# A change to a kernel

A Trainium2 kernel in raw Bass for eight cores. Each change is traced through the code before it is run; then its result is given, and at the end why.

## The inputs

From the reference program:

~~~python
kernel_name = 'mk_seq_postln_d1_jaxref_4096_993f40'
def setup_inputs(seed: int = 0):
    np.random.seed(seed)
    _w = jnp.asarray
    def _L0_attn_setup():
        import jax, jax.numpy as jnp
        import numpy as np
        import math
        HIDDEN = 4096
        N_HEADS = 32
        N_KV_HEADS = 8
        HEAD_DIM = HIDDEN // N_HEADS
        GROUPS = N_HEADS // N_KV_HEADS
        ROPE_THETA = 10000.0
        TOKEN_BUDGET = 128
        INIT_BUDGET = 128
        RECENT_BUDGET = 128
        CHUNK = 16
        B, S = (1, 2048)
        def _rotate_half(x):
            x1, x2 = jnp.split(x, 2, axis=-1)
            return jnp.concatenate([-x2, x1], axis=-1)
        def _rope(seq_len, dtype):
            inv_freq = 1.0 / ROPE_THETA ** (jnp.arange(0, HEAD_DIM, 2, dtype=jnp.float32) / HEAD_DIM)
            freqs = jnp.arange(seq_len, dtype=jnp.float32)[:, None] * inv_freq[None, :]
            emb = jnp.concatenate([freqs, freqs], axis=-1)
            return (jnp.cos(emb).astype(dtype), jnp.sin(emb).astype(dtype))
        key = jax.random.key(seed)
        ks = jax.random.split(key, 5)
        sc = 0.02
        return {'hidden_states': jax.random.normal(ks[0], (B, S, HIDDEN), dtype=jnp.float32), 'wq': jax.random.normal(ks[1], (N_HEADS * HEAD_DIM, HIDDEN), dtype=jnp.float32) * sc, 'wk': jax.random.normal(ks[2], (N_KV_HEADS * HEAD_DIM, HIDDEN), dtype=jnp.float32) * sc, 'wv': jax.random.normal(ks[3], (N_KV_HEADS * HEAD_DIM, HIDDEN), dtype=jnp.float32) * sc, 'wo': jax.random.normal(ks[4], (HIDDEN, N_HEADS * HEAD_DIM), dtype=jnp.float32) * sc}
    _L0_attn_in = _L0_attn_setup()
    def _L0_ffn_setup():
        import jax, jax.numpy as jnp
        import numpy as np
        BATCH, SEQ, D = (2, 2048, 4096)
        K, TOPK, RANK = (64, 16, 16)
        ALPHA = 32.0
        SCALING = ALPHA / RANK
        key = jax.random.key(seed)
        k1, k2, k3, k4 = jax.random.split(key, 4)
        x = jax.random.normal(k1, (BATCH, SEQ, D), dtype=jnp.float32)
        A = jax.random.normal(k2, (K, RANK, D), dtype=jnp.float32) * 0.02
        B = jax.random.normal(k3, (K, D, RANK), dtype=jnp.float32) * 0.02
        Wr = jax.random.normal(k4, (K, D), dtype=jnp.float32) * 0.02
        return {'x': x, 'A': A, 'B': B, 'Wr': Wr}
    _L0_ffn_in = _L0_ffn_setup()
    _d = {
        "L0_attn_hidden_states": _L0_attn_in["hidden_states"],
        "L0_attn_wq": _L0_attn_in["wq"],
        "L0_attn_wk": _L0_attn_in["wk"],
        "L0_attn_wv": _L0_attn_in["wv"],
        "L0_attn_wo": _L0_attn_in["wo"],
        "L0_ffn_A": _L0_ffn_in["A"],
        "L0_ffn_B": _L0_ffn_in["B"],
        "L0_ffn_Wr": _L0_ffn_in["Wr"],
    }
    _x0 = _d["L0_attn_hidden_states"]
    _d["L0_attn_hidden_states"] = jax.random.normal(jax.random.fold_in(jax.random.key(seed), 1), (4, 2048, 4096), dtype=_x0.dtype)
    del _x0
    return _d
~~~

## The kernel

This version passes the check below. Parts that the changes do not touch are left out, as marked.

~~~python
import numpy as np
import contextlib
import concourse.bass as bass
import concourse.mybir as mybir
from concourse.bass_utils import run_bass_kernel_spmd
F32 = mybir.dt.float32
BF16 = mybir.dt.bfloat16
AF = mybir.ActivationFunctionType
ALU = mybir.AluOpType
AX = mybir.AxisListType
NEG = -1e30
D = 4096
HD = 128
NH = 32
NKV = 8
S = 2048
NUNIT = 8
OWN = 1024
SCALE = 1.0 / float(np.sqrt(HD))
ORDER = [7, 0, 6, 1, 5, 2, 4, 3]
NSTEP = NH * NUNIT
def _unit(n):
    return ORDER[n % NUNIT]
def _halves(i):
    return [min(1024, 256 * (i + 1) - 1024 * a) for a in range(1 if i < 4 else 2)]
def _mids(i):
    if i == 0:
        return []
    return [(0, 2 * i)] if i <= 4 else [(0, 8), (8, 2 * i - 8)]
def _sums(counts):
    return [0] + np.cumsum(counts).tolist()
HALF = _sums([len(_halves(_unit(n))) for n in range(NSTEP)])
PIECE_STEP = [n for n in range(NSTEP) for w in _halves(_unit(n))]
MULT = _sums([len(_mids(_unit(n))) for n in range(NSTEP)])
MASKED = _sums([1 if _unit(n) else 0 for n in range(NSTEP)])
def _items(q):
    return [("K", 0)] + [("Q", 0)] * (q % 2) + [("K", 1)] + [("V", x) for x in range(4)]
ITEMS = [(q, kind, x) for q in range(4) for kind, x in _items(q)]
NFIRST = len(ITEMS)
FIRST_ROPES = [item for item in ITEMS if item[1] != "V"]
FIRST_BANK = {("K", 0): 0, ("K", 1): 1, ("Q", 0): 2, ("V", 0): 4, ("V", 1): 5, ("V", 2): 6, ("V", 3): 7}
def _jobs():
    jobs = []
    for g in range(NKV):
        if g > 1:
            jobs += [("K", g, q, 6 * g) for q in range(4)]
        if g > 0:
            jobs += [("V", g, q, 6 * g + 1) for q in range(4)]
        for x in range(4):
            if g or x:
                jobs += [("Q", 4 * g + x, hf, 6 * g + 2 + x) for hf in range(2)]
    return jobs
JOBS = _jobs()
ROPES = [len(FIRST_ROPES) + k for k in _sums([1 if kind != "V" else 0 for kind, g, x, b in JOBS])]
VALS = _sums([1 if kind == "V" else 0 for kind, g, x, b in JOBS])
NBLOCK = 48
RING = [b for b in range(4, NBLOCK) if b != 6]
BLOCK_END = {b: j for j, (kind, g, x, b) in enumerate(JOBS)}
Q_READY = {g: ROPES[j + 1] for j, (kind, g, x, b) in enumerate(JOBS) if kind == "Q" and x == 1}
Q_READY[0] = len(FIRST_ROPES)
PER_HEAD = [4, 3, 3, 3] + [4] * (NH - 4)
NEAR_LAST = [FIRST_ROPES.index((q, "K", 1)) for q in range(4)] + [
    ROPES[j] for j, (kind, g, x, b) in enumerate(JOBS) if kind == "K"]
def _near(kind, g, x):
    return x if g < 2 else 4 * (g - 1) + x
def _count(kind):
    return 128 if kind == "V" else 32
FEED_SHARE = {7: 5.0, 0: 1.7, 6: 4.2, 1: 2.5, 5: 3.8, 2: 2.9, 4: 3.4, 3: 3.3}
def _plan():
# ... lines 70 to 73 left out
    tail = False
    for n in range(NSTEP + 3):
        row = [0, 0]
        if n < NSTEP:
            jobs_here = PER_HEAD[n // NUNIT]
            for p in range(2):
                target += jobs_here * FEED_SHARE[_unit(n)] / total / 2
                while j < len(JOBS) and j + m / _count(JOBS[j][0]) < target - 1e-6:
                    if m == _count(JOBS[j][0]) // 2 and j > 0:
                        rots[j - 1] = (n, p)
                    m += 1
                    row[p] += 1
                    if m == _count(JOBS[j][0]):
                        ends[j] = (n, p)
                        j, m = j + 1, 0
                if j == len(JOBS) and not tail and ends[j - 1] < (n, p):
                    rots[j - 1] = (n, p)
                    row[p] += 1
                    tail = True
        feed.append(row)
    return feed, ends, rots
FEED, JOB_END, ROT_AT = _plan()
LAST_JOB = JOB_END[len(JOBS) - 1][0]
NSPILL = 28
PART_FROM = 243
def _part_plan():
    feed, ends = [[0, 0] for n in range(NSTEP + 3)], {}
    slots = range(PART_FROM, NSTEP)
    total = sum(FEED_SHARE[_unit(n)] for n in slots)
    target, done = 0.0, 0
    for n in slots:
        for p in range(2):
            target += FEED_SHARE[_unit(n)] / total / 2
            upto = min(NUNIT * NSPILL, int(round(target * NUNIT * NSPILL)))
            for k in range(done, upto):
                if k % NSPILL == NSPILL - 1:
                    ends[k // NSPILL] = (n, p)
            feed[n][p] = upto - done
            done = upto
    return feed, ends
PART_FEED, PART_END = _part_plan()
def _jobs_at(table, n, p, kinds):
    return [j for j in range(len(JOBS)) if table[j] == (n, p) and JOBS[j][0] in kinds]
def _transposes():
    order = [("x", u, g) for u in (0, 1) for g in range(4)]
    for u in range(NUNIT):
        order += [("x", u + 2, g) for g in range(4) if u + 2 < NUNIT]
        if u:
            order.append(("h", u - 1, 0))
    order.append(("h", NUNIT - 1, 0))
    return {key: k for k, key in enumerate(order)}
TT = _transposes()
class Tensors:
    pass
def _drams(nc):
    t = Tensors()
    din = lambda n, sh, dt=F32: nc.dram_tensor(n, sh, dt, kind="ExternalInput").ap()
    t.xo = din("xo", [OWN, D])
    t.xk = din("xk", [4, 128, 32 * 512])
    t.wall = din("wall", [NBLOCK, 128, 32 * 128])
    t.wop = din("wop", [32, 128, 8 * 512])
    t.ap = din("ap", [8, 128, 4 * 1024])
    t.wrp = din("wrp", [128, 32 * 64])
    t.bp = din("bp", [8, 128, D])
    t.ownp = din("ownp", [HD, 2, OWN])
    t.nearp = din("nearp", [4, HD, 2, 256])
    t.cneg0 = din("cneg0", [128, 128], BF16)
    t.cneg = din("cneg", [128, 128], BF16)
    t.tri = din("tri", [128, 128], BF16)
    t.initm = din("initm", [128, 128], BF16)
    t.ident = din("ident", [128, 128], BF16)
    t.rotPT = din("rotPT", [128, 128], BF16)
    t.y = nc.dram_tensor("y", [OWN, D], F32, kind="ExternalOutput").ap()
    t.oscr = nc.dram_tensor("oscr", [128, NUNIT, NH, 128], BF16, kind="Internal").ap()
    t.x1scr = nc.dram_tensor("x1scr", [OWN, D], F32, kind="Internal").ap()
    t.abscr = nc.dram_tensor("abscr", [16, 128, D], BF16, kind="Internal").ap()
    return t
def _allocate(nc, t):
    keep = contextlib.ExitStack()
    sb = lambda n, sh, dt: keep.enter_context(nc.sbuf_tensor(n, sh, dt))
    t.identb = sb("identb", [128, 128], BF16)
    with contextlib.ExitStack() as s:
        sb = lambda n, sh, dt: s.enter_context(nc.sbuf_tensor(n, sh, dt))
# ... lines 157 to 159 left out
        with contextlib.ExitStack() as a:
            a.enter_context(nc.sbuf_tensor("V0skip", [128, 16, 130], BF16))
            t.wq1b = a.enter_context(nc.sbuf_tensor("wq1b", [128, 16 * 128], BF16))
        t.V = [sb(f"V{j}", [128, 16, 130], BF16) for j in range(2)]
        t.Q = [sb(f"Q{j}", [128, OWN], BF16) for j in range(2)]
        with contextlib.ExitStack() as a:
            t.wq1a = a.enter_context(nc.sbuf_tensor("wq1a", [128, 16 * 128], BF16))
        t.Q += [sb("Q2", [128, OWN], BF16)]
        t.OT = sb("OT", [128, NUNIT, 128], BF16)
        t.tab = sb("tab", [HD, 2, 6, 256], F32)
        with contextlib.ExitStack() as a:
            t.wq0 = a.enter_context(nc.sbuf_tensor("wq0", [128, 32 * 128], BF16))
            t.wk1 = a.enter_context(nc.sbuf_tensor("wk1", [128, 32 * 128], BF16))
        t.E = [sb(f"E{j}", [128, 1024], BF16) for j in range(4)]
        t.PT = [sb(f"PT{j}", [128, 8, 128], BF16) for j in range(4)]
        t.Osb = [sb(f"Osb{j}", [128, OWN], BF16) for j in range(2)]
        t.kb = sb("kb", [128, 512], BF16)
        t.m1 = sb("m1", [128, 512], F32)
        t.cneg0b = sb("cneg0b", [128, 128], BF16)
        t.cnegb = sb("cnegb", [128, 128], BF16)
        t.trib = sb("trib", [128, 128], BF16)
        t.initb = sb("initb", [128, 128], BF16)
        t.rotb = sb("rotb", [128, 128], BF16)
        t.Cm = sb("Cm", [128, 128], F32)
        t.M01 = sb("M01", [128, 128], BF16)
        t.wm = sb("wm", [128, 128], BF16)
        t.t8 = sb("t8", [128, 8], F32)
        t.ngm = [sb(f"ngm{j}", [128, 1], F32) for j in range(2)]
        t.rz = [sb(f"rz{j}", [128, 1], F32) for j in range(2)]
    with contextlib.ExitStack() as s:
        t.pS = [s.enter_context(nc.psum_tensor(f"pS{j}", [128, 1024], F32)) for j in range(2)]
        t.pp = [s.enter_context(nc.psum_tensor(f"pp{j}", [128, 512], F32)) for j in range(2)]
        t.po = [s.enter_context(nc.psum_tensor(f"po{j}", [128, 512], F32)) for j in range(2)]
    with contextlib.ExitStack() as s:
        t.ps = [s.enter_context(nc.psum_tensor(f"ps{j}", [128, 512], F32)) for j in range(8)]
    with contextlib.ExitStack() as s:
        sb = lambda n, sh, dt: s.enter_context(nc.sbuf_tensor(n, sh, dt))
        with contextlib.ExitStack() as a:
            t.OTr = a.enter_context(nc.sbuf_tensor("OTr", [128, NUNIT, NH, 128], BF16))
        with contextlib.ExitStack() as a:
            t.A = [a.enter_context(nc.sbuf_tensor(f"A{j}", [128, 4 * 1024], BF16)) for j in range(8)]
        t.Y = [sb(f"Y{j}", [128, D], F32) for j in range(4)]
        with contextlib.ExitStack() as a:
            t.wo = [a.enter_context(nc.sbuf_tensor(f"wo{j}", [128, 8 * 512], BF16)) for j in range(4)]
        t.B = [sb(f"B{j}", [128, D], BF16) for j in range(4)]
        with contextlib.ExitStack() as a:
            t.part = [a.enter_context(nc.sbuf_tensor(f"part{j}", [128, 512], F32)) for j in range(NUNIT)]
        t.xz = [sb(f"xz{j}", [128, D], F32) for j in range(2)]
        t.z = [sb(f"z{j}", [128, D], BF16) for j in range(NUNIT)]
        t.hgT = [sb(f"hgT{j}", [128, 1024], BF16) for j in range(4)]
        t.wr = sb("wr", [128, 32 * 64], BF16)
        t.bns = sb("bns", [128, 8, 6], F32)
        t.mv = [sb(f"mv{j}", [128, 2], F32) for j in range(2)]
        t.sd = [sb(f"sd{j}", [128, 1], F32) for j in range(2)]
        t.eps = sb("eps", [128, 1], F32)
        t.rstd = [sb(f"rstd{j}", [128, 1], F32) for j in range(2)]
        t.nmr = [sb(f"nmr{j}", [128, 1], F32) for j in range(2)]
        t.R = sb("R", [128, 64], F32)
        t.rep = sb("rep", [128, 64], F32)
        t.t8a = sb("t8a", [128, 8], F32)
        t.t8b = sb("t8b", [128, 8], F32)
        t.ngmr = sb("ngmr", [128, 1], F32)
        t.ee = sb("ee", [128, 64], F32)
        t.g0 = sb("g0", [128, 64], F32)
        t.zg = sb("zg", [128, 1], F32)
        t.rzg = sb("rzg", [128, 1], F32)
        t.G = sb("G", [128, 64], F32)
    t.hg = [t.z[u][:, 0:1024] for u in range(NUNIT)]
    t.hT = [t.hgT[u][:] if u < 4 else t.z[u][:, 1024:2048] for u in range(NUNIT)]
    t.Bp = t.B + t.z[0:4]
    t.yb = [t.Y[u % 4] if u < 6 else t.xz[u % 2] for u in range(NUNIT)]
    with contextlib.ExitStack() as s:
        t.pb = [s.enter_context(nc.psum_tensor(f"pb{j}", [128, 512], F32)) for j in range(8)]
    with contextlib.ExitStack() as s:
        t.ptt = [s.enter_context(nc.psum_tensor(f"ptt{j}", [128, 1024], BF16)) for j in range(2)]
        with contextlib.ExitStack() as a:
            for j in range(2):
                a.enter_context(nc.psum_tensor(f"pskip{j}", [128, 512], F32))
            t.ph = [a.enter_context(nc.psum_tensor(f"ph{j}", [128, 1024], F32)) for j in range(2)]
    keep.close()
SEMS = (
    ["const", "bar", "ones", "cast"]
    + [f"w_in{j}{a}" for j in range(5) for a in "ab"] + [f"xk_in{j}" for j in range(32)] + ["st_mm", "v0_ev"]
    + ["p_mm", "kb_ok", "rot_mm", "m1_ok", "m2_ok", "rope_ok", "v_ev"]
    + ["s_mm", "cm_ok", "t8_ok", "ngm_ok", "m01_ok", "wm_ok", "exp_ok", "p_ok",
       "wn_ok", "n_ok", "pt_in0", "pt_in1", "pt_in2", "pt_in3", "near_in0", "near_in1", "av_mm", "rz_ok", "o_ev", "ot_tr", "o_out"]
    + [f"ot_in{u}" for u in range(NUNIT)] + ["wp_mm", "wp_ev", "xz_in0", "xz_in1", "wr_in"] + [f"wo_in{j}" for j in range(4)]
    + ["wo_mm", "pc_mm", "w7_mm", "zd_ok", "za_ok"]
    + ["res_ok", "bn_ok", "mv_ok", "eps_ok", "sd_ok", "rstd_ok", "nmr_ok", "x1b_ok", "x1f_ok", "x1_out", "tt_mm", "tt_ev"]
    + [f"a_in{j}" for j in range(8)] + [f"b_in{j}" for j in range(8)] + ["r_mm", "a_mm"]
    + ["rcp_ok", "ga_ok", "gn_ok", "gr_ok", "gb_ok", "ge_ok", "g0_ok", "gz_ok", "g_ok", "hg_ok"]
    + ["b_mm", "zz_ok", "y_ok"] + [f"y_in{j}" for j in range(6)] + [f"y_out{j}" for j in range(4)]
)
CONST_DMAS = 7
def _arrive(eng, s, stage):
    eng.nop().then_inc(s["bar"], 1)
    eng.wait_ge(s["bar"], 5 * stage)
def pe_rotate(te, t, s, r, bank):
    te.wait_ge(s["kb_ok"], r + 1)
    te.matmul(bank[:], t.rotb[:], t.kb[:], start=True, stop=True).then_inc(s["rot_mm"], 1)
def _own(t, x, ch):
    return t.X[:, 2 * x:2 * x + 2, ch, :].rearrange("p a (b c) -> p a b c", c=256)[:, :, :, 128:256]
def pe_start(te, t, s):
    for q in range(4):
        for k in range(8):
            te.wait_ge(s[f"xk_in{8 * q + k}"], 16)
            for kind, x in _items(q):
                bank = t.ps[FIRST_BANK[kind, x]]
                w = {("K", 0): t.wb[0], ("K", 1): t.wk1, ("Q", 0): t.wq0}.get((kind, x), t.wb[1])
                sem = {("K", 0): "w_in0", ("K", 1): "w_in3", ("Q", 0): "w_in2"}.get((kind, x), "w_in1")
                if k % 4 == 0 and x < 2 and q < 2:
                    te.wait_ge(s[sem + "ab"[k // 4]], 16)
                if k == 0 and kind == "V" and q > 0:
                    te.wait_ge(s["v0_ev"], 4 * (q - 1) + x + 1)
# ... lines 274 to 287 left out
                if k == 7:
                    ins.then_inc(s["st_mm"], 1)
        for r, item in enumerate(FIRST_ROPES):
            if item[0] == q:
                pe_rotate(te, t, s, r, t.ps[FIRST_BANK[item[1:]]])
def pe_projection(te, t, s):
    for j, (kind, g, x, blk) in enumerate(JOBS):
        bank = t.pp[j % 2]
        place = RING.index(blk) if blk != 3 else 0
# ... lines 297 to 303 left out
        for m in range(_count(kind)):
# ... lines 305 to 322 left out
            yield
    pe_rotate(te, t, s, ROPES[len(JOBS) - 1], t.pp[(len(JOBS) - 1) % 2])
    yield
def pe_partial(te, t, s):
    for u in range(NUNIT):
        bank = t.pp[(len(JOBS) + u) % 2]
        te.wait_ge(s[f"ot_in{u}"], 16)
        if u < 2:
            te.wait_ge(s["rope_ok"], ROPES[len(JOBS) - 1 + u])
        else:
            te.wait_ge(s["wp_ev"], u - 1)
        for hh in range(NSPILL):
# ... lines 335 to 342 left out
            yield
def pe_scores(te, t, s, n):
    i, h = _unit(n), n // NUNIT
    q = t.Q[h % 3][:, i * 128:(i + 1) * 128]
    kk = t.K[(h // 4) % 2]
    if n % NUNIT == 0:
        te.wait_ge(s["rope_ok"], Q_READY[h])
    for a, width in enumerate(_halves(i)):
        k = HALF[n] + a
        ps = t.pS[k % 2]
        last = a == len(_halves(i)) - 1
        if k >= 2:
            te.wait_ge(s["exp_ok"], k - 1)
        for c in range(0, width, 512):
            wd = min(512, width - c)
            ins = te.matmul(ps[:, c:c + wd], q, kk[:, a * 1024 + c:a * 1024 + c + wd],
                            start=True, stop=True)
        if a == 0:
            ins = te.matmul(ps[:, 0:128], t.identb[:], t.cneg0b[:], start=False, stop=True, skip_group_check=True)
        if last:
            ins = te.matmul(ps[:, width - 128:width], t.identb[:], t.cnegb[:], start=False, stop=True,
                            skip_group_check=True)
        ins.then_inc(s["s_mm"], 1)
def pe_output(te, t, s, n):
    i, h = _unit(n), n // NUNIT
    if n % 32 == 0 and n > 0:
        te.wait_ge(s["v_ev"], 4 * (h // 4))
        te.wait_ge(s["ones"], 2)
    if n > 1:
        te.wait_ge(s["o_ev"], n - 1)
    for kt in range(2 * (i + 1)):
        k = HALF[n] + kt // 8
        if kt % 8 == 0:
            te.wait_ge(s[f"pt_in{k % 4}"], 16 * (k // 4 + 1))
        ins = te.matmul(t.po[n % 2][:, 0:129], t.PT[k % 4][:, kt % 8, :],
                        t.V[(h // 4) % 2][:, kt, 0:129], start=(kt == 0), stop=(kt == 2 * i + 1))
    ins.then_inc(s["av_mm"], 1)
def pe_program(te, t, s):
    te.wait_ge(s["const"], 16 * CONST_DMAS)
    te.wait_ge(s["ones"], 1)
    pe_start(te, t, s)
    te.wait_ge(s["v0_ev"], 16)
    feed = pe_projection(te, t, s)
    part = pe_partial(te, t, s)
    for n in range(NSTEP + 3):
        if n < NSTEP:
            pe_scores(te, t, s, n)
        for m in range(FEED[n][0]):
            next(feed)
        for m in range(PART_FEED[n][0]):
            next(part)
        for m in range(FEED[n][1]):
            next(feed)
        for m in range(PART_FEED[n][1]):
            next(part)
        if 2 <= n < NSTEP + 2:
            pe_output(te, t, s, n - 2)
    _arrive(te, s, 1)
    for dt in range(7):
        for hh in range(NSPILL if dt == 0 else 0, NH):
            if hh % 8 == 0:
                te.wait_ge(s[f"wo_in{hh // 8}"], 16 * (dt + 1))
            for u in range(NUNIT):
                if hh == 0 and dt == 1:
                    te.wait_ge(s["zd_ok"], u + 1)
                if hh == 0 and dt > 1 and u % 2 == 0:
                    te.wait_ge(s["zd_ok"], 8 + 4 * (dt - 2) + u // 2 + 1)
                if hh == 0 and dt > 1 and u % 2 == 1:
                    te.wait_ge(s["za_ok"], 4 * (dt - 2) + u // 2 + 1)
                ins = te.matmul(t.pb[u][:], t.OTr[:, u, hh, :], t.wo[hh // 8][:, (hh % 8) * 512:(hh % 8 + 1) * 512],
                                start=(hh == (NSPILL if dt == 0 else 0)), stop=(hh == 31))
                if hh == 31:
                    ins.then_inc(s["wo_mm"], 1)
            if hh % 8 == 7 and hh < 31:
                ins.then_inc(s["pc_mm"], 1)
    for u in range(NUNIT):
        te.wait_ge(s["zd_ok" if u % 2 == 0 else "za_ok"], (28 if u % 2 == 0 else 20) + u // 2 + 1)
        for hh in range(NH):
            if u == 0 and hh % 8 == 0:
                te.wait_ge(s[f"wo_in{hh // 8}"], 16 * 8)
            ins = te.matmul(t.pb[u][:], t.OTr[:, u, hh, :], t.wo[hh // 8][:, (hh % 8) * 512:(hh % 8 + 1) * 512],
                            start=(hh == 0), stop=(hh == 31))
            if hh % 8 == 7 and u in (5, 7):
                if hh == 31:
# ... lines 427 to 476 left out
def pe_bank(te, t, s, use):
    if use < 2:
        te.wait_ge(s["za_ok"], 24 + use + 1)
    else:
        te.wait_ge(s["tt_ev"], use - 1)
    return t.ptt[use % 2]
def pe_x1t(te, t, s, u, g):
    te.wait_ge(s["x1b_ok"], u + 1)
    bank = pe_bank(te, t, s, TT["x", u, g])
    for k in range(8):
        ins = te.transpose(bank[:, k * 128:(k + 1) * 128], t.z[u][:, (8 * g + k) * 128:(8 * g + k + 1) * 128],
                           t.identb[:])
    ins.then_inc(s["tt_mm"], 1)
def pe_ht(te, t, s, u):
    te.wait_ge(s["hg_ok"], u + 1)
    bank = pe_bank(te, t, s, TT["h", u, 0])
    for k in range(8):
        ins = te.transpose(bank[:, k * 128:(k + 1) * 128], t.hg[u][:, k * 128:(k + 1) * 128], t.identb[:])
    ins.then_inc(s["tt_mm"], 1)
def _table(t, trig, kind, g, x):
    if kind == "Q":
        return t.tab[:, trig, 2 + 2 * x:4 + 2 * x, :].rearrange("p a b -> p (a b)")
    near = _near(kind, g, x) % 2
    both = t.tab[:, trig, near:3 + x:2 + x - near, :]
    return both.rearrange("p k (b c) -> p b k c", c=128)
def _tiles(kind, a):
    return a if kind == "Q" else a.rearrange("p (b k c) -> p b k c", k=2, c=128)
def dve_rope(v, t, s, r, kind, g, x, bank, early):
    out = t.K[g % 2][:, x * 512:(x + 1) * 512] if kind == "K" else t.Q[g % 3][:, x * 512:(x + 1) * 512]
# ... lines 506 to 519 left out
    if kind == "K" and g >= 2 and x == 0:
        v.wait_ge(s["s_mm"], HALF[32 * (g - 1)])
    if kind == "Q" and g >= 3:
        v.wait_ge(s["s_mm"], HALF[8 * (g - 2)])
    v.tensor_tensor(out, bank[:], t.m1[:], ALU.add).then_inc(s["rope_ok"], 1)
def dve_choose(v, t, s, n):
    i = _unit(n)
    nch = 16 * (i + 1)
    for a, width in enumerate(_halves(i)):
        v.wait_ge(s["s_mm"], HALF[n] + a + 1)
        v.tensor_reduce(t.Cm[:, a * 64:a * 64 + width // 16],
                        t.pS[(HALF[n] + a) % 2][:, 0:width].rearrange("p (c k) -> p c k", k=16),
                        AX.X, ALU.max).then_inc(s["cm_ok"], 1)
    v.wait_ge(s["cm_ok"], HALF[n + 1])
    v.max(out=t.t8[:], in_=t.Cm[:, 0:nch]).then_inc(s["t8_ok"], 1)
    v.wait_ge(s["t8_ok"], n + 1)
    if n >= 2:
        v.wait_ge(s["exp_ok"], HALF[n - 1])
    v.tensor_scalar(t.ngm[n % 2][:], t.t8[:, 0:1], -SCALE, None, ALU.mult).then_inc(s["ngm_ok"], 1)
    if i:
        if MASKED[n]:
            v.wait_ge(s["wm_ok"], MASKED[n])
        v.scalar_tensor_tensor(t.M01[:, 0:nch], t.Cm[:, 0:nch], t.t8[:, 7:8], t.initb[:, 0:nch],
                               ALU.is_ge, ALU.max).then_inc(s["m01_ok"], 1)
def dve_inverse(v, t, s, n):
    v.wait_ge(s["av_mm"], n + 1)
    if n > 1:
        v.wait_ge(s["o_ev"], n - 1)
    v.reciprocal(t.rz[n % 2][:], t.po[n % 2][:, 128:129]).then_inc(s["rz_ok"], 1)
def dve_mask(v, t, s, n):
    i = _unit(n)
    v.wait_ge(s["m01_ok"], MASKED[n + 1])
    for kt0, nt in _mids(i):
        v.wait_ge(s["exp_ok"], HALF[n] + 1 if kt0 + nt <= 8 else HALF[n + 1])
        e = t.E[(HALF[n] + kt0 // 8) % 4]
        part = e[:, 0:nt * 128].rearrange("p (c k) -> p c k", k=16)
        v.tensor_tensor(part, part, t.M01[:, kt0 * 8:(kt0 + nt) * 8].to_broadcast([128, nt * 8, 16]),
                        ALU.mult).then_inc(s["p_ok"], 1)
def dve_program(v, t, s):
    v.memset(t.V[0][:, :, 128:129], 1.0).then_inc(s["ones"], 1)
    v.wait_ge(s["const"], 16 * CONST_DMAS)
    for r, (q, kind, x) in enumerate(FIRST_ROPES):
        dve_rope(v, t, s, r, kind, x if kind == "K" else 0, q if kind == "K" else q // 2,
                 t.ps[FIRST_BANK[kind, x]], True)
    for n in range(NSTEP + 3):
        if n < NSTEP:
            dve_choose(v, t, s, n)
        for j in _jobs_at(ROT_AT, n, 0, "KQ"):
            dve_rope(v, t, s, ROPES[j], *JOBS[j][0:3], t.pp[j % 2], False)
        if 3 <= n < NSTEP + 3:
            dve_inverse(v, t, s, n - 3)
        if n < NSTEP and _unit(n):
            dve_mask(v, t, s, n)
        if n == 8:
            v.wait_ge(s["p_mm"], 2)
            v.memset(t.V[1][:, :, 128:129], 1.0).then_inc(s["ones"], 1)
        for j in _jobs_at(ROT_AT, n, 1, "KQ"):
            dve_rope(v, t, s, ROPES[j], *JOBS[j][0:3], t.pp[j % 2], False)
    v.wait_ge(s["o_ev"], NSTEP)
    _arrive(v, s, 1)
    v.memset(t.eps[:], 1e-5).then_inc(s["eps_ok"], 1)
# ... lines 581 to 596 left out
def dve_stats(v, t, s, k):
    v.wait_ge(s["bn_ok"], 8 * (k + 1))
    v.bn_aggr(t.mv[k % 2][:], t.bns[:].rearrange("p a b -> p (a b)")).then_inc(s["mv_ok"], 1)
    v.wait_ge(s["sd_ok"], k + 1)
    v.reciprocal(t.rstd[k % 2][:], t.sd[k % 2][:]).then_inc(s["rstd_ok"], 1)
    v.wait_ge(s["rstd_ok"], k + 1)
    v.tensor_scalar(t.nmr[k % 2][:], t.mv[k % 2][:, 0:1], t.rstd[k % 2][:, 0:1], -1.0,
                    ALU.mult, ALU.mult).then_inc(s["nmr_ok"], 1)
# ... lines 605 to 617 left out
def dve_gates(v, t, s, u):
# ... lines 619 to 631 left out
    v.wait_ge(s["g0_ok"], u + 1)
    v.reciprocal(t.rzg[:], t.zg[:]).then_inc(s["gz_ok"], 1)
    v.wait_ge(s["gz_ok"], u + 1)
    v.tensor_scalar(t.G[:], t.g0[:], t.rzg[:, 0:1], 2.0, ALU.mult, ALU.mult).then_inc(s["g_ok"], 1)
# ... lines 636 to 654 left out
    if u < 2:
        v.wait_ge(s["x1f_ok"], 7 + u)
    else:
        v.wait_ge(s["y_ok"], u - 1)
    dve_stats(v, t, s, NUNIT + u)
def act_projected(sc, t, s, j):
    kind, g, x, blk = JOBS[j]
    sc.wait_ge(s["p_mm"], j + 1)
    if kind == "V":
        if g >= 2 and x == 0:
            sc.wait_ge(s["av_mm"], 32 * (g - 1))
        sc.copy(t.V[g % 2][:, 4 * x:4 * x + 4, 0:128],
                t.pp[j % 2][:].rearrange("p (b c) -> p b c", c=128)).then_inc(s["v_ev"], 1)
    else:
        act_half(sc, t, s, ROPES[j], t.pp[j % 2])
def act_half(sc, t, s, r, bank):
    if r:
        sc.wait_ge(s["rot_mm"], r)
        sc.wait_ge(s["m1_ok"], r)
    sc.copy(t.kb[:], bank[:]).then_inc(s["kb_ok"], 1)
def act_partial(sc, t, s, u):
    sc.wait_ge(s["wp_mm"], u + 1)
    sc.copy(t.part[u][:], t.pp[(len(JOBS) + u) % 2][:]).then_inc(s["wp_ev"], 1)
def act_exp(sc, t, s, n):
    i = _unit(n)
    sc.wait_ge(s["ngm_ok"], n + 1)
    for b, width in enumerate(_halves(i)):
        k = HALF[n] + b
        if k >= 4:
            sc.wait_ge(s[f"pt_in{k % 4}"], 16 * (k // 4))
        sc.activation(t.E[k % 4][:, 0:width], t.pS[k % 2][:, 0:width], AF.Exp,
                      bias=t.ngm[n % 2][:, 0:1], scale=SCALE).then_inc(s["exp_ok"], 1)
def act_output(sc, t, s, n):
    i, hh = _unit(n), n // NUNIT
    sc.wait_ge(s["rz_ok"], n + 1)
    if n % 8 == 0 and hh > 1:
        sc.wait_ge(s["ot_tr"], 16 * (hh - 1))
    sc.activation(t.Osb[hh % 2][:, i * 128:(i + 1) * 128], t.po[n % 2][:, 0:128], AF.Copy,
                  scale=t.rz[n % 2][:, 0:1]).then_inc(s["o_ev"], 1)
def act_program(sc, t, s):
    for k, (q, kind, x) in enumerate(ITEMS):
        sc.wait_ge(s["st_mm"], k + 1)
        if kind == "V":
            sc.copy(t.V[0][:, 4 * q + x, 0:128], t.ps[FIRST_BANK[kind, x]][:, 0:128]).then_inc(s["v0_ev"], 1)
        else:
            act_half(sc, t, s, FIRST_ROPES.index((q, kind, x)), t.ps[FIRST_BANK[kind, x]])
    for n in range(NSTEP + 3):
        for j in _jobs_at(JOB_END, n, 0, "KVQ"):
            act_projected(sc, t, s, j)
        for u in [u for u in range(NUNIT) if PART_END[u] == (n, 0)]:
            act_partial(sc, t, s, u)
        if n < NSTEP:
            act_exp(sc, t, s, n)
        if 3 <= n < NSTEP + 3:
            act_output(sc, t, s, n - 3)
        for j in _jobs_at(JOB_END, n, 1, "KVQ"):
            act_projected(sc, t, s, j)
        for u in [u for u in range(NUNIT) if PART_END[u] == (n, 1)]:
            act_partial(sc, t, s, u)
    sc.wait_ge(s["o_ev"], NSTEP)
    _arrive(sc, s, 1)
    for dt in range(1, 7):
        for u in range(1, NUNIT, 2):
            sc.wait_ge(s["wo_mm"], 8 * dt + u + 1)
            sc.copy(t.z[u][:, dt * 512:(dt + 1) * 512], t.pb[u][:]).then_inc(s["za_ok"], 1)
    sc.wait_ge(s["eps_ok"], 1)
    for u in range(3):
        act_last(sc, t, s, u)
    act_norm_b(sc, t, s, 0)
    act_norm_f(sc, t, s, 0)
    act_last(sc, t, s, 3)
    act_norm_b(sc, t, s, 1)
    act_norm_f(sc, t, s, 1)
    act_last(sc, t, s, 4)
    for g in range(4):
        act_x1t(sc, t, s, 0, g)
    act_last(sc, t, s, 5)
    act_last(sc, t, s, 6)
    act_norm_b(sc, t, s, 2)
    act_norm_f(sc, t, s, 2)
    for g in range(4):
        act_x1t(sc, t, s, 1, g)
# ... lines 737 to 759 left out
def act_last(sc, t, s, u):
    sc.wait_ge(s["w7_mm"], u + 1)
    sc.copy(t.z[u][:, 7 * 512:8 * 512], t.pb[u][:]).then_inc(s["za_ok"], 1)
def act_sd(sc, t, s, k):
    sc.wait_ge(s["mv_ok"], k + 1)
    sc.activation(t.sd[k % 2][:], t.mv[k % 2][:, 1:2], AF.Sqrt, bias=t.eps[:, 0:1]).then_inc(s["sd_ok"], 1)
def act_norm_b(sc, t, s, u):
    act_sd(sc, t, s, u)
    sc.wait_ge(s["nmr_ok"], u + 1)
    sc.activation(t.z[u][:], t.xz[u % 2][:], AF.Identity, bias=t.nmr[u % 2][:, 0:1],
                  scale=t.rstd[u % 2][:, 0:1]).then_inc(s["x1b_ok"], 1)
def act_norm_f(sc, t, s, u):
    sc.wait_ge(s["x1b_ok"], u + 1)
    sc.activation(t.xz[u % 2][:], t.xz[u % 2][:], AF.Identity, bias=t.nmr[u % 2][:, 0:1],
                  scale=t.rstd[u % 2][:, 0:1]).then_inc(s["x1f_ok"], 1)
def act_x1t(sc, t, s, u, g):
    use = TT["x", u, g]
    sc.wait_ge(s["tt_mm"], use + 1)
    sc.copy(t.z[u][:, g * 1024:(g + 1) * 1024], t.ptt[use % 2][:]).then_inc(s["tt_ev"], 1)
def act_ht(sc, t, s, u):
    use = TT["h", u, 0]
    sc.wait_ge(s["tt_mm"], use + 1)
    sc.copy(t.hT[u], t.ptt[use % 2][:]).then_inc(s["tt_ev"], 1)
def pool_half(gp, t, s, blk, dst, sem, a):
    gp.dma_start(out=dst, in_=t.wall[blk, :, a * 2048:(a + 1) * 2048]).then_inc(s[f"w_in{sem}" + "ab"[a]], 16)
def pool_quarter(gp, t, s, place, a):
    blk = RING[place]
    if place >= 2:
        gp.wait_ge(s["p_mm"], BLOCK_END[RING[place - 2]] + 1)
    else:
        gp.wait_ge(s["st_mm"], NFIRST)
    gp.dma_start(out=t.wb[place % 2][:, a * 1024:(a + 1) * 1024],
                 in_=t.wall[blk, :, a * 1024:(a + 1) * 1024]).then_inc(s[f"w_in{place % 2}" + "ab"[a // 2]], 16)
def pool_x(gp, t, s, tq, ks):
    for k in ks:
        gp.dma_start(out=t.X[:, tq, 4 * k:4 * k + 4, :],
                     in_=t.xk[tq, :, 2048 * k:2048 * (k + 1)]).then_inc(s[f"xk_in{8 * tq + k}"], 16)
def pool_near(gp, t, s, n):
    i = _unit(n)
    gp.wait_ge(s["m01_ok"], MASKED[n + 1])
    if MASKED[n]:
        gp.wait_ge(s["n_ok"], MASKED[n])
    gp.tensor_tensor(t.wm[:].rearrange("p (c k) -> p c k", k=16), t.trib[:].rearrange("p (c k) -> p c k", k=16),
                     t.M01[:, 16 * i:16 * i + 8].to_broadcast([128, 8, 16]), ALU.add).then_inc(s["wm_ok"], 1)
    gp.wait_ge(s["wm_ok"], MASKED[n + 1])
    gp.tensor_scalar(t.wm[:], t.wm[:], 1.0, None, ALU.min).then_inc(s["wn_ok"], 1)
    gp.wait_ge(s["wn_ok"], MASKED[n + 1])
    gp.wait_ge(s["exp_ok"], HALF[n + 1])
    at = 256 * i % 1024
    near = t.E[(HALF[n] + i // 4) % 4][:, at:at + 128]
    gp.tensor_tensor(near, near, t.wm[:], ALU.mult).then_inc(s["n_ok"], 1)
def pool_m1(gp, t, s, j):
    kind, g, x, blk = JOBS[j]
    r = ROPES[j]
    gp.wait_ge(s["kb_ok"], r + 1)
    if r:
        gp.wait_ge(s["rope_ok"], r)
    if kind == "K":
        load = _near(kind, g, x)
        gp.wait_ge(s[f"near_in{load % 2}"], 16 * (load // 2 + 1))
    gp.tensor_tensor(_tiles(kind, t.m1[:]), _tiles(kind, t.kb[:]), _table(t, 0, kind, g, x),
                     ALU.mult).then_inc(s["m1_ok"], 1)
def pool_program(gp, t, s):
# ... lines 823 to 835 left out
    gp.wait_ge(s["const"], 16 * CONST_DMAS)
    for n in range(NSTEP + 3):
        for place in range(len(RING)):
            free = JOB_END[BLOCK_END[RING[place - 2]]][0] + 1 if place >= 2 else 0
            if free <= n < free + 4:
                pool_quarter(gp, t, s, place, n - free)
        if n in range(LAST_JOB + 1, LAST_JOB + 9, 2):
            gp.wait_ge(s["p_mm"], len(JOBS))
            pool_wo(gp, t, s, (n - LAST_JOB - 1) // 2)
        if n >= 8 and n % 3 == 2 and (n - 8) // 3 < 64:
            k, c = (n - 8) // 12, (n - 8) // 3 % 4
            src = t.ap[k] if k < 8 else t.bp[k - 8]
            gp.dma_start(out=t.abscr[k, 32 * c:32 * c + 32], in_=src[32 * c:32 * c + 32]).then_inc(s["cast"], 16)
        if n < NSTEP and _unit(n):
            pool_near(gp, t, s, n)
        for j in [j for p in range(2) for j in _jobs_at(JOB_END, n, p, "KQ")]:
            pool_m1(gp, t, s, j)
    _arrive(gp, s, 1)
    gp.dma_start(out=t.wr[:], in_=t.wrp).then_inc(s["wr_in"], 16)
    for k in range(4, 32):
        dt, q = (k - 4) // 4, k % 4
        if q < 3:
            gp.wait_ge(s["pc_mm"], 3 * dt + q + 1)
        else:
            gp.wait_ge(s["wo_mm"], 8 * (dt + 1))
        pool_wo(gp, t, s, k)
    _arrive(gp, s, 2)
def pool_wo(gp, t, s, k):
    gp.dma_start(out=t.wo[k % 4][:], in_=t.wop[k]).then_inc(s[f"wo_in{k % 4}"], 16)
def sp_program(sp, t, s):
    for dst, src in ((t.identb, t.ident), (t.rotb, t.rotPT), (t.cneg0b, t.cneg0), (t.cnegb, t.cneg), (t.trib, t.tri),
                     (t.initb, t.initm)):
        sp.dma_start(out=dst[:], in_=src).then_inc(s["const"], 16)
    sp.dma_start(out=t.tab[:, :, 2:6, :], in_=t.ownp.rearrange("p a (q c) -> p a q c", c=256)).then_inc(s["const"], 16)
    for load in range(6):
        sp_near(sp, t, s, load)
    for n in range(NSTEP + 3):
        if n % 8 == 2 and n >= 10:
            sp_head(sp, t, s, n // 8 - 1)
        if n < NSTEP:
            for b in range(len(_halves(_unit(n)))):
                sp_weights(sp, t, s, n, b)
        for load in range(6, len(NEAR_LAST)):
            if n == 1 + max(ROT_AT[j][0] for j in range(len(JOBS)) if ROPES[j] == NEAR_LAST[load - 2]
                            and JOBS[j][0] == "K"):
                sp_near(sp, t, s, load)
        if n % 8 == 2 and 10 <= n < 8 * NSPILL + 10:
            hh = n // 8 - 1
            sp.wait_ge(s["ot_tr"], 16 * (hh + 1))
            sp.dma_start(out=t.oscr[:, :, hh, :], in_=t.OT[:]).then_inc(s["o_out"], 16)
        if n == LAST_JOB + 4:
            sp.wait_ge(s["o_out"], 16 * NSPILL)
            sp.wait_ge(s["p_mm"], len(JOBS))
        if n in range(LAST_JOB + 4, LAST_JOB + 20, 2):
            u = (n - LAST_JOB - 4) // 2
            sp.dma_start(out=t.OTr[:, u, 0:NSPILL, :], in_=t.oscr[:, u, 0:NSPILL, :]).then_inc(s[f"ot_in{u}"], 16)
    sp.wait_ge(s["ot_tr"], 16 * NH)
    _arrive(sp, s, 1)
    for u in (1, 0):
        if u == 0:
            sp.wait_ge(s["zd_ok"], 8)
        sp.dma_start(out=t.xz[u][:], in_=t.xo[u * 128:(u + 1) * 128, :]).then_inc(s[f"xz_in{u}"], 16)
    sp.wait_ge(s["cast"], 16 * 64)
    for u in range(NUNIT):
        sp.wait_ge(s["w7_mm"], u + 1)
        sp.dma_start(out=t.A[u][:], in_=t.abscr[u]).then_inc(s[f"a_in{u}"], 16)
        if u == 2:
            sp_x1(sp, t, s, 0)
# ... lines 904 to 927 left out
def sp_weights(sp, t, s, n, b):
    i = _unit(n)
    k = HALF[n] + b
    tiles = _halves(i)[b] // 128
    if i == 0:
        sp.wait_ge(s["exp_ok"], HALF[n + 1])
    else:
        sp.wait_ge(s["p_ok"], MULT[n] + 1 if b == 0 else MULT[n + 1])
        if b == len(_halves(i)) - 1:
            sp.wait_ge(s["n_ok"], MASKED[n + 1])
    if k >= 4:
        sp.wait_ge(s["av_mm"], PIECE_STEP[k - 4] + 1)
    sp.dma_start_transpose(out=t.PT[k % 4][:, 0:tiles, :],
                           in_=t.E[k % 4][:, 0:128 * tiles]).then_inc(s[f"pt_in{k % 4}"], 16)
def sp_near(sp, t, s, load):
    if load >= 2:
        sp.wait_ge(s["rope_ok"], NEAR_LAST[load - 2] + 1)
    sp.dma_start(out=t.tab[:, :, load % 2, :], in_=t.nearp[load % 4]).then_inc(s[f"near_in{load % 2}"], 16)
def sp_head(sp, t, s, hh):
    sp.wait_ge(s["o_ev"], 8 * (hh + 1))
    if hh >= NSPILL:
        sp.wait_ge(s["p_mm"], len(JOBS))
        sp.dma_start_transpose(out=t.OTr[:, :, hh, :], in_=t.Osb[hh % 2][:]).then_inc(s["ot_tr"], 16)
    else:
        if hh:
            sp.wait_ge(s["o_out"], 16 * hh)
        sp.dma_start_transpose(out=t.OT[:], in_=t.Osb[hh % 2][:]).then_inc(s["ot_tr"], 16)
def sp_x1(sp, t, s, u):
    sp.wait_ge(s["x1f_ok"], u + 1)
    sp.dma_start(out=t.x1scr[u * 128:(u + 1) * 128, :], in_=t.xz[u % 2][:]).then_inc(s["x1_out"], 16)
    sp.wait_ge(s["x1_out"], 16 * (u + 1))
    sp.dma_start(out=t.xz[u % 2][:], in_=t.xo[(u + 2) * 128:(u + 3) * 128, :]).then_inc(s[f"xz_in{u % 2}"], 16)
def sp_b(sp, t, s, k):
    sp.wait_ge(s["tt_mm"], TT["h", k - 4, 0] + 1)
    sp.dma_start(out=t.Bp[k][:], in_=t.abscr[8 + k]).then_inc(s[f"b_in{k}"], 16)
def sp_resid(sp, t, s, u):
    sp.dma_start(out=t.yb[u][:], in_=t.x1scr[u * 128:(u + 1) * 128, :]).then_inc(s[f"y_in{u}"], 16)
def build(nc):
    t = _drams(nc)
    _allocate(nc, t)
    with contextlib.ExitStack() as es:
        s = {name: es.enter_context(nc.semaphore(name)) for name in SEMS}
        with nc.Block() as block:
            block.tensor(lambda te: pe_program(te, t, s))
            block.vector(lambda v: dve_program(v, t, s))
            block.scalar(lambda sc: act_program(sc, t, s))
            block.gpsimd(lambda gp: pool_program(gp, t, s))
            block.sync(lambda sp: sp_program(sp, t, s))
def _weight_blocks(wq, wk, wv):
    blocks = []
    for g in range(NKV):
        blocks += [wk[g * 128:(g + 1) * 128], wv[g * 128:(g + 1) * 128]]
        blocks += [wq[(4 * g + x) * 128:(4 * g + x + 1) * 128] for x in range(4)]
    a = np.stack(blocks).reshape(NBLOCK, 128, 32, 128)
    return np.ascontiguousarray(a.transpose(0, 3, 2, 1)).reshape(NBLOCK, 128, 32 * 128)
def host_inputs(inputs):
    import ml_dtypes
# ... lines 985 to 1007 left out
    for c in range(8):
# ... lines 1009 to 1020 left out
        initm[:, (8 if par == 0 else 0):(16 if par == 0 else 8)] = 1.0
        in_maps.append({
            "xo": np.ascontiguousarray(xb[rows]), "xk": xk, "wall": wall, "wop": wop,
            "ap": ap, "wrp": wrp, "bp": bp,
# ... lines 1025 to 1030 left out
        })
        metas.append((b, rows))
    return in_maps, metas
_CACHE = {}
def get_nc():
    if "nc" not in _CACHE:
        nc = bass.Bass("TRN2", target_bir_lowering=False)
        build(nc)
        _CACHE["nc"] = nc
    return _CACHE["nc"]
def kernel(**inputs):
    nc = get_nc()
    in_maps, metas = host_inputs(inputs)
    res = run_bass_kernel_spmd(nc, in_maps, core_ids=list(range(8)))
    out = np.zeros((4, S, D), np.float32)
    for c in range(8):
        b, rows = metas[c]
        out[b, rows] = np.asarray(res.results[c]["y"], dtype=np.float32)
    return out
~~~

## The check

Each version is built for the chip and then run in the instruction-level simulator with its race detector on. The run must end, and the outputs must be finite and agree with the reference within bounds. A version can fail by a data race, a semaphore race, a deadlock, NaN or inf, wrong values, a read of memory that it has not written, or a refusal by the build. The simulator fills memory that was never written with NaN and refuses most reads of bytes that still belong to an earlier tile.

## Change 1, to the kernel above

~~~diff
--- before.py
+++ after.py
@@ -125,6 +125,20 @@
 TT = _transposes()
 class Tensors:
     pass
+def _by_pe(n):
+    return _unit(n) < 4 or n >= LAST_JOB + 2
+def _piece_counts():
+    dma, pe, by = [], [], [0, 0, 0, 0]
+    done = 0
+    for k, n in enumerate(PIECE_STEP):
+        if _by_pe(n):
+            done += 1
+        else:
+            by[k % 4] += 1
+        dma.append(by[k % 4])
+        pe.append(done)
+    return dma, pe
+BY_DMA, BY_PE = _piece_counts()
 def _drams(nc):
     t = Tensors()
     din = lambda n, sh, dt=F32: nc.dram_tensor(n, sh, dt, kind="ExternalInput").ap()
@@ -189,7 +203,8 @@
     with contextlib.ExitStack() as s:
         t.pS = [s.enter_context(nc.psum_tensor(f"pS{j}", [128, 1024], F32)) for j in range(2)]
         t.pp = [s.enter_context(nc.psum_tensor(f"pp{j}", [128, 512], F32)) for j in range(2)]
-        t.po = [s.enter_context(nc.psum_tensor(f"po{j}", [128, 512], F32)) for j in range(2)]
+        t.pt = s.enter_context(nc.psum_tensor("pt", [128, 1024], BF16))
+        t.po = s.enter_context(nc.psum_tensor("po", [128, 512], F32))
     with contextlib.ExitStack() as s:
         t.ps = [s.enter_context(nc.psum_tensor(f"ps{j}", [128, 512], F32)) for j in range(8)]
     with contextlib.ExitStack() as s:
@@ -242,7 +257,7 @@
     + [f"w_in{j}{a}" for j in range(5) for a in "ab"] + [f"xk_in{j}" for j in range(32)] + ["st_mm", "v0_ev"]
     + ["p_mm", "kb_ok", "rot_mm", "m1_ok", "m2_ok", "rope_ok", "v_ev"]
     + ["s_mm", "cm_ok", "t8_ok", "ngm_ok", "m01_ok", "wm_ok", "exp_ok", "p_ok",
-       "wn_ok", "n_ok", "pt_in0", "pt_in1", "pt_in2", "pt_in3", "near_in0", "near_in1", "av_mm", "rz_ok", "o_ev", "ot_tr", "o_out"]
+       "wn_ok", "n_ok", "pt_in0", "pt_in1", "pt_in2", "pt_in3", "t_mm", "pt_ev", "near_in0", "near_in1", "av_mm", "rz_ok", "o_ev", "ot_tr", "o_out"]
     + [f"ot_in{u}" for u in range(NUNIT)] + ["wp_mm", "wp_ev", "xz_in0", "xz_in1", "wr_in"] + [f"wo_in{j}" for j in range(4)]
     + ["wo_mm", "pc_mm", "w7_mm", "zd_ok", "za_ok"]
     + ["res_ok", "bn_ok", "mv_ok", "eps_ok", "sd_ok", "rstd_ok", "nmr_ok", "x1b_ok", "x1f_ok", "x1_out", "tt_mm", "tt_ev"]
@@ -368,15 +383,31 @@
     if n % 32 == 0 and n > 0:
         te.wait_ge(s["v_ev"], 4 * (h // 4))
         te.wait_ge(s["ones"], 2)
-    if n > 1:
-        te.wait_ge(s["o_ev"], n - 1)
+    if n > 0:
+        te.wait_ge(s["o_ev"], n)
     for kt in range(2 * (i + 1)):
         k = HALF[n] + kt // 8
-        if kt % 8 == 0:
-            te.wait_ge(s[f"pt_in{k % 4}"], 16 * (k // 4 + 1))
-        ins = te.matmul(t.po[n % 2][:, 0:129], t.PT[k % 4][:, kt % 8, :],
+        if kt % 8 == 0 and _by_pe(n):
+            te.wait_ge(s["pt_ev"], BY_PE[k])
+        if kt % 8 == 0 and not _by_pe(n):
+            te.wait_ge(s[f"pt_in{k % 4}"], 16 * BY_DMA[k])
+        ins = te.matmul(t.po[:, 0:129], t.PT[k % 4][:, kt % 8, :],
                         t.V[(h // 4) % 2][:, kt, 0:129], start=(kt == 0), stop=(kt == 2 * i + 1))
     ins.then_inc(s["av_mm"], 1)
+def pe_weights(te, t, s, n, b):
+    i = _unit(n)
+    k = HALF[n] + b
+    if i == 0:
+        te.wait_ge(s["exp_ok"], HALF[n + 1])
+    else:
+        te.wait_ge(s["p_ok"], MULT[n] + 1 if b == 0 else MULT[n + 1])
+        if b == len(_halves(i)) - 1:
+            te.wait_ge(s["n_ok"], MASKED[n + 1])
+    if BY_PE[k] > 1:
+        te.wait_ge(s["pt_ev"], BY_PE[k] - 1)
+    for kt in range(_halves(i)[b] // 128):
+        ins = te.transpose(t.pt[:, kt * 128:(kt + 1) * 128], t.E[k % 4][:, kt * 128:(kt + 1) * 128], t.identb[:])
+    ins.then_inc(s["t_mm"], 1)
 def pe_program(te, t, s):
     te.wait_ge(s["const"], 16 * CONST_DMAS)
     te.wait_ge(s["ones"], 1)
@@ -391,10 +422,14 @@
             next(feed)
         for m in range(PART_FEED[n][0]):
             next(part)
+        if 1 <= n <= NSTEP and _by_pe(n - 1):
+            pe_weights(te, t, s, n - 1, 0)
         for m in range(FEED[n][1]):
             next(feed)
         for m in range(PART_FEED[n][1]):
             next(part)
+        if 1 <= n <= NSTEP and _by_pe(n - 1) and len(_halves(_unit(n - 1))) == 2:
+            pe_weights(te, t, s, n - 1, 1)
         if 2 <= n < NSTEP + 2:
             pe_output(te, t, s, n - 2)
     _arrive(te, s, 1)
@@ -545,7 +580,7 @@
     v.wait_ge(s["av_mm"], n + 1)
     if n > 1:
         v.wait_ge(s["o_ev"], n - 1)
-    v.reciprocal(t.rz[n % 2][:], t.po[n % 2][:, 128:129]).then_inc(s["rz_ok"], 1)
+    v.reciprocal(t.rz[n % 2][:], t.po[:, 128:129]).then_inc(s["rz_ok"], 1)
 def dve_mask(v, t, s, n):
     i = _unit(n)
     v.wait_ge(s["m01_ok"], MASKED[n + 1])
@@ -680,16 +715,26 @@
     sc.wait_ge(s["ngm_ok"], n + 1)
     for b, width in enumerate(_halves(i)):
         k = HALF[n] + b
-        if k >= 4:
-            sc.wait_ge(s[f"pt_in{k % 4}"], 16 * (k // 4))
+        if k >= 4 and _by_pe(PIECE_STEP[k - 4]):
+            sc.wait_ge(s["t_mm"], BY_PE[k - 4])
+        if k >= 4 and not _by_pe(PIECE_STEP[k - 4]):
+            sc.wait_ge(s[f"pt_in{k % 4}"], 16 * BY_DMA[k - 4])
         sc.activation(t.E[k % 4][:, 0:width], t.pS[k % 2][:, 0:width], AF.Exp,
                       bias=t.ngm[n % 2][:, 0:1], scale=SCALE).then_inc(s["exp_ok"], 1)
+def act_weights(sc, t, s, n, b):
+    k = HALF[n] + b
+    tiles = _halves(_unit(n))[b] // 128
+    sc.wait_ge(s["t_mm"], BY_PE[k])
+    if k >= 4:
+        sc.wait_ge(s["av_mm"], PIECE_STEP[k - 4] + 1)
+    sc.copy(t.PT[k % 4][:, 0:tiles, :],
+            t.pt[:, 0:tiles * 128].rearrange("p (k q) -> p k q", q=128)).then_inc(s["pt_ev"], 1)
 def act_output(sc, t, s, n):
     i, hh = _unit(n), n // NUNIT
     sc.wait_ge(s["rz_ok"], n + 1)
     if n % 8 == 0 and hh > 1:
         sc.wait_ge(s["ot_tr"], 16 * (hh - 1))
-    sc.activation(t.Osb[hh % 2][:, i * 128:(i + 1) * 128], t.po[n % 2][:, 0:128], AF.Copy,
+    sc.activation(t.Osb[hh % 2][:, i * 128:(i + 1) * 128], t.po[:, 0:128], AF.Copy,
                   scale=t.rz[n % 2][:, 0:1]).then_inc(s["o_ev"], 1)
 def act_program(sc, t, s):
     for k, (q, kind, x) in enumerate(ITEMS):
@@ -705,6 +750,9 @@
             act_partial(sc, t, s, u)
         if n < NSTEP:
             act_exp(sc, t, s, n)
+        if 1 <= n <= NSTEP and _by_pe(n - 1):
+            for b in range(len(_halves(_unit(n - 1)))):
+                act_weights(sc, t, s, n - 1, b)
         if 3 <= n < NSTEP + 3:
             act_output(sc, t, s, n - 3)
         for j in _jobs_at(JOB_END, n, 1, "KVQ"):
@@ -872,7 +920,7 @@
     for n in range(NSTEP + 3):
         if n % 8 == 2 and n >= 10:
             sp_head(sp, t, s, n // 8 - 1)
-        if n < NSTEP:
+        if n < NSTEP and not _by_pe(n):
             for b in range(len(_halves(_unit(n)))):
                 sp_weights(sp, t, s, n, b)
         for load in range(6, len(NEAR_LAST)):
~~~

### Trace

1. The hunks, in order.
   - `_by_pe`, `_piece_counts`: `BY_DMA` and `BY_PE` count pieces per route.
   - `_allocate`: `po` goes from two banks to one; a bf16 `pt` [128,1024] is new.
   - `SEMS`: gains `t_mm` and `pt_ev`.
   - `pe_output`: waits `o_ev` n, then `pt_ev` or `pt_in`, and writes `t.po`.
   - `pe_weights` (new): transposes E pieces into `pt`. `pe_program` calls it for step n-1.
   - `dve_inverse`, `act_output`: read the single `po`.
   - `act_exp`: the guard on reusing E changes.
   - `act_weights` (new): copies `pt` to PT; called after `act_exp`.
   - `sp_program`: skips steps taken by PE.

2. PSUM space and aliases. `pS` takes 2 x 4 KiB (banks 0-3), `pp` banks 4-5, `pt` 1024 x 2 B = 2 KiB (bank 6), `po` bank 7. That is eight banks exactly. Banks 6 and 7 held V items 2 and 3 in `pe_start`; `te.wait_ge(s["v0_ev"], 16)` puts their evacuation before the loop. Later `pb` reuses every bank, but only after `_arrive(te, s, 1)`, and ACT arrives after its last `act_weights` and `act_output`.

3. Legality. `te.transpose(t.pt[...], t.E[...], t.identb[:])` has bf16 in and out. The Trainium skill's PSUM page says that a 2-byte transpose writes pairs of slots as one word; each output here is 128 contiguous slots starting at a multiple of 256 B, so elements land where addressed. Up to eight share a bank and none accumulates. ScalarE may read bf16 from PSUM. Shapes agree: `t.PT[k % 4][:, 0:tiles, :]` against the `pt` view [128, tiles, 128]. Row = key, column = query, the layout that `pe_output` uses as its stationary operand. The names in `SEMS` now total about 153, below the 256 on the core, of which some are reserved.

4. Counters by hand. ORDER 7,0,6,1,5,2,4,3 gives pieces 2,1,2,1,2,1,2,1, so HALF = 0,2,3,5,6,8,9,11,12. Early PE steps are 1,3,5,7 with pieces 2,5,8,11, and BY_PE there is 1,2,3,4. Residue 0: piece 0 DMA (BY_DMA 1), 4 DMA (2), 8 PE (stays 2), 12 DMA (3). `sp_weights` adds 16 per DMA piece, so `16 * BY_DMA[k]` is exactly the total through k. Can two DMAs on one `pt_in` be in flight? Piece k+4 waits `av_mm` for the step of piece k, whose matmuls waited for piece k's data; with a PE piece between, k+8 waits for a still later step. The partial-count hazard does not arise.

5. E reuse. `act_exp` for k waits on `t_mm` >= BY_PE[k-4] when the earlier piece went through PE, otherwise on `pt_in` >= 16*BY_DMA[k-4]. Exp of piece 6 waits for `t_mm` 1, the transposes of piece 2. Exp of piece 12 waits for `t_mm` 3, which is piece 8. `t_mm` sits on the last transpose, and the TensorE page says MATMULs complete in program order. The old reader is therefore done.

6. E readiness. For unit 0, `pe_weights` waits `exp_ok` HALF[n+1]. For units 1-3 with one piece it waits `p_ok` MULT[n]+1 and `n_ok` MASKED[n+1]; both the DVE multiply and the Pool multiply follow the exp. For two pieces in the tail, unit 4 has one middle range, (0,8); its second piece needs `n_ok`, whose producer itself waited `exp_ok` HALF[n+1]. Units 5-7 need MULT[n+1] for b=1. These are the conditions in `sp_weights`.

7. `pt` and PT. Transposes of piece k wait for `pt_ev` BY_PE[k]-1, so every earlier copy out of bank 6 has ended; the copy waits for `t_mm` BY_PE[k]. PE and ACT never meet in the bank. `act_weights` waits `av_mm` PIECE_STEP[k-4]+1 before overwriting PT, and `pe_output` waits `pt_ev` BY_PE[k]. A later DMA into the slot waits `av_mm` too. Closed for both directions.

8. Single `po`. Before `pe_output(n)`, `o_ev` >= n means that `act_output(n-1)` has read it; that read waited `rz_ok` n, so the DVE reciprocal of n-1 is finished as well. DVE reads only after `av_mm` n+1, ACT only after `rz_ok` n+1. No two engines hold bank 7 together.

9. Deadlock, middle trip n. PE: scores(n), feed 0, weights(n-1,0), feed 1, weights(n-1,1), output(n-2). ACT: jobs of half 0, exp(n), weights(n-1), output(n-3), jobs of half 1.
   - Output(n-2) needs `act_output(n-3)` of the same trip; that stands behind `act_weights(n-1,*)`, whose transposes PE issued earlier in the trip.
   - `dve_inverse(n-3)` needs output(n-3), from PE trip n-1.
   - Weights(n-1,1) needs the copy of half 0, behind exp(n), which needs only scores(n) and `dve_choose(n)`.
   - `act_weights(n-1)` needs `av_mm` for at most step n-3 (trip n-1): two pieces per step gives k-4 in n-3, single pieces give n-4.

10. Could feed 1 need ACT's half-1 jobs of the same trip? A half-trip runs at most about 0.375 job if `total` is the sum of shares (`_plan` is partly left out), while a rotation comes half a job after its job ends. The needed `kb_ok` then comes from half 0 or an earlier trip, before `act_weights`. Pool's `pool_near(n-1)` follows only `pool_m1` of trips up to n-2, so `n_ok` arrives.

11. Tail and SP. At n % 8 == 2, `sp_head` waits `o_ev` n-2, now behind `act_weights(n-1)`. Does PE need an SP transfer queued behind that? With LAST_JOB near 233 by the same sum, `ot_in0..7` go out at trips 237, 239, ... 251. Partials start in about trips 243, 244, 246, 248, 249, 250, 252, 254, so each load precedes its use. A tail trip's `act_partial` in half 1 is needed only 28 units or more later, by then in a later trip. `pool_near` and the `sp_near` loads keep a trip or more of slack. No cycle appears.

12. First and last trips. Step 1 transposes at trip 2, with BY_PE 1 and no `pt_ev` wait. Step 255 transposes at n = 256 = NSTEP, allowed by `1 <= n <= NSTEP`, ACT copies it in the same trip, and output(255) follows at 257. Every PE step is skipped by SP, so no piece is moved twice or missed.

13. Weighing. No fault was met. The riskiest new access is the write of the lone `po`, closed by `te.wait_ge(s["o_ev"], n)`; the next is the trip-level PE/ACT coupling, closed by PE issuing its transposes before `pe_output`. The remaining doubt is in the left-out lines of `_plan` and `pe_projection`. The forecast is that the version passes.

Verdict before the run: it passes the check (chance of passing: 88 in 100).

### Result

The version passed the check.

## Why change 1 passed

A near version failed with a data race:

~~~text
PsumBankConflict: PSUM bank conflict (core 0): DVE READ(po) and the earlier PE WRITE(po) both use PSUM bank 7, partitions 0-31, and nothing orders them: the earlier instruction is PE instruction #945 and engine DVE is only synchronized with PE instructions through #932.
Prior Instruction I-1084 :  PE Matmult out=[dt.float32@po_set+256:[[512, 128], [1, 129]]] in=[dt.bfloat16@V0_set+130:[[2080, 128], [1, 129]], dt.bfloat16@PT2_set+128:[[1024, 128], [1, 128]]] start_tensor_calc=False stop_tensor_calc=True tile_size=(128, 128) tile_position=(0, 0)  update:S[av_mm]++1
[cut]
~~~

From that version to this one:

~~~diff
--- before.py
+++ after.py
@@ -205,6 +205,5 @@
         t.pp = [s.enter_context(nc.psum_tensor(f"pp{j}", [128, 512], F32)) for j in range(2)]
         t.pt = s.enter_context(nc.psum_tensor("pt", [128, 1024], BF16))
-        po = s.enter_context(nc.psum_tensor("po", [128, 512], F32))
-        t.po = [po[:, 256 * j:256 * j + 256] for j in range(2)]
+        t.po = s.enter_context(nc.psum_tensor("po", [128, 512], F32))
     with contextlib.ExitStack() as s:
         t.ps = [s.enter_context(nc.psum_tensor(f"ps{j}", [128, 512], F32)) for j in range(8)]
@@ -385,6 +384,6 @@
         te.wait_ge(s["v_ev"], 4 * (h // 4))
         te.wait_ge(s["ones"], 2)
-    if n > 1:
-        te.wait_ge(s["o_ev"], n - 1)
+    if n > 0:
+        te.wait_ge(s["o_ev"], n)
     for kt in range(2 * (i + 1)):
         k = HALF[n] + kt // 8
@@ -393,5 +392,5 @@
         if kt % 8 == 0 and not _by_pe(n):
             te.wait_ge(s[f"pt_in{k % 4}"], 16 * BY_DMA[k])
-        ins = te.matmul(t.po[n % 2][:, 0:129], t.PT[k % 4][:, kt % 8, :],
+        ins = te.matmul(t.po[:, 0:129], t.PT[k % 4][:, kt % 8, :],
                         t.V[(h // 4) % 2][:, kt, 0:129], start=(kt == 0), stop=(kt == 2 * i + 1))
     ins.then_inc(s["av_mm"], 1)
@@ -582,5 +581,5 @@
     if n > 1:
         v.wait_ge(s["o_ev"], n - 1)
-    v.reciprocal(t.rz[n % 2][:], t.po[n % 2][:, 128:129]).then_inc(s["rz_ok"], 1)
+    v.reciprocal(t.rz[n % 2][:], t.po[:, 128:129]).then_inc(s["rz_ok"], 1)
 def dve_mask(v, t, s, n):
     i = _unit(n)
@@ -736,5 +735,5 @@
     if n % 8 == 0 and hh > 1:
         sc.wait_ge(s["ot_tr"], 16 * (hh - 1))
-    sc.activation(t.Osb[hh % 2][:, i * 128:(i + 1) * 128], t.po[n % 2][:, 0:128], AF.Copy,
+    sc.activation(t.Osb[hh % 2][:, i * 128:(i + 1) * 128], t.po[:, 0:128], AF.Copy,
                   scale=t.rz[n % 2][:, 0:1]).then_inc(s["o_ev"], 1)
 def act_program(sc, t, s):
~~~

The change could most easily have broken at the output accumulator: `po` shrinks from two banks to one, so PE's matmuls, DVE's `v.reciprocal` and ACT's scaled copy all meet in that one bank. What keeps it right is `te.wait_ge(s["o_ev"], n)` in `pe_output`. `o_ev` reaches n only when `act_output(n-1)` has completed; that copy waited `rz_ok` n, so the reciprocal of step n-1 is over as well. On the other side, DVE waits `av_mm` n+1 before it reads.

The near version already had one bank, cut into two column halves `po[:, 256 * j:256 * j + 256]`, and kept `te.wait_ge(s["o_ev"], n - 1)`. PE could then write one half while DVE or ACT still read the other. The message names this: DVE READ(po) against a PE write at `po_set+256`, bank 7, with DVE synchronized with PE only through #932 while the write is #945. Disjoint columns do not help. The PSUM skill page puts the rule at bank × quadrant, and the message reports the conflict for bank 7, partitions 0-31.

For `pt`, the waits on `t_mm` and on `pt_ev` at `BY_PE[k] - 1` keep PE and ACT apart.

On a chip. No chip run of this version is shown, and a pass in the simulator leaves that open.

The trace in hindsight. The forecast was right. Step 8 decided it: it closes the single bank in both directions with `o_ev` n, `rz_ok` and `av_mm`. One step is too narrow: step 9 says that exp(n) "needs only scores(n) and dve_choose(n)", but `act_exp` also waits on `t_mm` or `pt_in` for piece k-4. That piece belongs to step n-2 at the latest, which PE transposed in trip n-1 or SP moved in trip n-2, so the conclusion stands. The recount agrees: eight banks, HALF up to 12, BY_PE 1, 2, 3, 4 at pieces 2, 5, 8, 11, and BY_DMA 1, 2, 2, 3 at pieces 0, 4, 8, 12. Steps 10 and 11 rest on left-out lines of `_plan` and `pe_projection`: "0.375 job", "LAST_JOB near 233" and the trips of the `ot_in` loads are conditional, while the trips of the partials follow from `_part_plan`, which is printed in full. The pass settles the doubt over a deadlock between PE, ACT and SP in the simulator; it does not confirm the conditional numbers.

To carry over. When a double-buffered PSUM accumulator is reduced to one bank, check that the producer's wait covers the previous step's last reader, not the one before; splitting that bank by columns does not keep the engines apart.
